# A change to a kernel

A Trainium2 kernel in raw Bass. Each change is traced through the code before it is run; then its result is given, and at the end why.

## The inputs

From the reference program:

~~~python
kernel_name = 'mk_gnn_preln_d4_gnn_r8_1b7988'
~~~

The reference program's inputs, by name, type and shape:

~~~text
x: float32 [6250, 128]
src: int32 [106250]
dst: int32 [106250]
edge_attr_128: float32 [106250, 128]
L0_gnn_W: float32 [128, 128]
L0_gnn_a: float32 [256]
L1_gnn_W1_w: float32 [128, 128]
L1_gnn_W1_b: float32 [128]
L1_gnn_W2_w: float32 [128, 128]
L1_gnn_W2_b: float32 [128]
L1_gnn_Watt_w: float32 [128, 128]
L1_gnn_Watt_b: float32 [128]
L1_gnn_a: float32 [256, 1]
L2_gnn_W_pre: float32 [128, 128]
L2_gnn_b_pre: float32 [128]
L2_gnn_W_conv: float32 [3, 128, 128]
L2_gnn_b_conv: float32 [3, 128]
L2_gnn_W_upd: float32 [3, 256, 128]
L2_gnn_b_upd: float32 [3, 128]
L3_gnn_W_f: float32 [384, 128]
L3_gnn_b_f: float32 [128]
L3_gnn_W_s: float32 [384, 128]
L3_gnn_b_s: float32 [128]
~~~

## The kernel

This version passes the check below. Parts that the changes do not touch are left out, as marked.

~~~python
from contextlib import ExitStack
import concourse.bass as bass
from concourse import mybir
F32 = mybir.dt.float32
BF16 = mybir.dt.bfloat16
I32 = mybir.dt.int32
ALU = mybir.AluOpType
ACT = mybir.ActivationFunctionType
AX = mybir.AxisListType
RMAX = bass.bass_isa.ReduceOp.max
P = 128
N = 6250
# ... lines 13 to 17 left out
BUCKETS = BLKS + 1
COLS = 832
LASTROW = E - (P - 1) * COLS
PADS = P * COLS - E
PADKEY = BLKS * P
U = 4
RING = 4
ARING = 10
TILES = 880
BATCHES = TILES // U
PITCH = TILES + 1
ROWS = -(-E // P)
CHUNKS = -(-TILES // P)
ONCE = ROWS * P - E
assert ROWS + BLKS - 1 <= TILES and ROWS + BLKS + PADS // P <= PITCH and BATCHES % RING == BATCHES % ARING == BUCKETS % 2 == 0
# ... lines 33 to 38 left out
BESIDE = (COLS // SU - 20, 4, 8, 8)
SLAB = NB * 131 + 36
W_ATT = 131
DB = 2
DBATCHES = NB // DB
def steps(eng, count, ring, lag, step, load=None):
    def peeled(s):
        if load is None:
            step(s, s % ring)
        else:
            step(s, s % ring, load.words(s, 1)[0] if load.lag <= s < count + load.lag else None)
    for s in range(ring):
        peeled(s)
    if count > ring:
        with eng.Fori(1, count // ring) as i:
            words = load.words(i * ring, ring) if load else None
            for r in range(ring):
                step(i * ring + r, r, *([words[r]] if load else []))
    for s in range(count, count + lag):
        peeled(s)
class BlockWords:
# ... lines 60 to 65 left out
    def blocks(self, word):
        return [self.nc.s_assert_within(
            self.eng.snap((word >> (8 * k)) & 63), 0, BLKS - 1,
            skip_runtime_bounds_check_because="a tile's block is counted over BLKS - 1 blocks") for k in range(U)]
def past(s, lag):
    return not isinstance(s, int) or s >= lag
def within(s, count):
    return not isinstance(s, int) or s < count
def hold_wait(eng, passed):
    eng.sem_inc(passed, 1)
def gnn(nc, io, out):
    with ExitStack() as ctx:
        def sb(name, shape, dt=F32):
            return ctx.enter_context(nc.sbuf_tensor(name, shape, dt))
# ... lines 80 to 94 left out
        rings = sb("rings", [P, RING * U * 3 * D])
        rows, rows2 = rings[:, 0:RING * U * 2 * D], rings[:, RING * U * 2 * D:]
# ... lines 97 to 108 left out
        by_src = {"idx": sb("src_idx", [P, TILES], I32), "lo": sb("src_lo", [P, TILES]),
                  "words": sb("src_words", [1, BATCHES], I32), "same": sb("src_same", [P, TILES])}
        by_dst = {"idx": sb("dst_idx", [P, TILES], I32), "lo": sb("dst_lo", [P, TILES]),
                  "words": sb("dst_words", [1, BATCHES], I32), "same": sb("dst_same", [P, TILES]),
                  "noloop": sb("dst_noloop", [P, TILES]), "edge": sb("dst_edge", [P, TILES], I32)}
        stage_idx = sb("stage_idx", [P, ARING, U], I32)
        stage_edge = sb("stage_edge", [P, RING, U], I32)
# ... lines 116 to 129 left out
        def constants():
            made = sem("c_made")
            with nc.Block() as block:
                @block.gpsimd
                def _(pool):
                    pool.memset(ident[:], 0.0).then_inc(made, 1)
                    pool.memset(tri[:], 1.0).then_inc(made, 1)
                    pool.iota(lane[:], pattern=[[1, P]], base=0, channel_multiplier=0,
                              allow_small_or_imprecise_dtypes=True).then_inc(made, 1)
                    pool.iota(lane_bf[:], pattern=[[1, P]], base=0, channel_multiplier=0,
                              allow_small_or_imprecise_dtypes=True).then_inc(made, 1)
                    pool.iota(part[:], pattern=[[0, 1]], base=0, channel_multiplier=1,
                              allow_small_or_imprecise_dtypes=True)
                    pool.wait_ge(made, 4)
                    pool.affine_select(out=ident[:], in_=ident[:], compare_op=ALU.not_equal, fill=1.0, base=0,
                                       pattern=[[-1, P]], channel_multiplier=1).then_inc(made, 1)
                    pool.affine_select(out=tri[:], in_=tri[:], compare_op=ALU.is_gt, fill=0.0, base=0,
                                       pattern=[[1, P]], channel_multiplier=-1).then_inc(made, 1)
# ... lines 148 to 154 left out
        def sort_views(home):
            work = slab_b
            col = lambda n: work[:, n * COLS:(n + 1) * COLS]
            return {"record": home[:, 0:COLS * REC].rearrange("p (c w) -> p c w", w=REC),
                    "slot": home[:, COLS * REC:COLS * (REC + 1)].bitcast(I32),
                    "key": col(0).bitcast(I32), "nbr": col(1).bitcast(I32), "blk": col(2), "mask": col(3),
                    "scan": col(4), "pos": col(5), "int": col(6).bitcast(I32), "int2": col(7).bitcast(I32),
                    "mask2": col(6), "scan2": col(7)}
        cnt = sb("cnt", [P, 64])
        base = sb("base", [P, 64])
# ... lines 165 to 168 left out
        row_of = sb("row_of", [P, 8])
        row_idx = sb("row_idx", [P, 8], I32)
        in_order = sb("in_order", [P, 1], I32)
        pick = sb("pick", [P, P])
        def place_edges(tag, key_in, nbr_in, home, table, order, with_loops, scatter_of=None):
            v = sort_views(home)
            loaded, ready, chain = sem(f"{tag}_loaded"), sem(f"{tag}_ready"), sem(f"{tag}_chain")
            counted, placed, summed = sem(f"{tag}_counted"), sem(f"{tag}_placed"), sem(f"{tag}_summed")
            picked = sem(f"{tag}_picked")
            cleared, masked, passed = sem(f"{tag}_cleared"), sem(f"{tag}_masked"), sem(f"{tag}_passed")
            listed, numbered = sem(f"{tag}_listed"), sem(f"{tag}_numbered")
            fill = rows[:, 0:TILES * REC]
            past_end, tile_no = slab_h[:, 0:CHUNKS * P], slab_h[:, 1024:1024 + CHUNKS * P]
            row_no = slab_h[0:1, 2048:2048 + TILES]
            nowhere = slab_h[0:1, 3072:3072 + P].bitcast(I32)
            last_i, last_f = slab_h[:, 3300:3301].bitcast(I32), slab_h[:, 3301:3302]
            with ExitStack() as local, nc.Block() as block:
                tot = local.enter_context(nc.psum_tensor(f"{tag}_tot", [P, 512], F32))
                bas = local.enter_context(nc.psum_tensor(f"{tag}_bas", [P, 512], F32))
                til = local.enter_context(nc.psum_tensor(f"{tag}_til", [P, 2, 512], F32))
                rno = local.enter_context(nc.psum_tensor(f"{tag}_rno", [P, 2, 512], F32))
                @block.sync
                def _(sp):
                    sp.wait_ge(ready, 1)
                    for dst, src in ((v["key"], key_in), (v["nbr"], nbr_in)):
                        sp.dma_start(dst[0:P - 1, :], src[0:(P - 1) * COLS].rearrange("(p c) -> p c", c=COLS)
                                     ).then_inc(loaded, 16)
                        sp.dma_start(dst[P - 1:P, 0:LASTROW],
                                     src[(P - 1) * COLS:E].rearrange("(p c) -> p c", p=1)).then_inc(loaded, 16)
                    if with_loops:
                        sp.dma_start(last_i[1:P, :], key_in[0:(P - 1) * COLS].rearrange("(p c) -> p c", c=COLS)
                                     [:, COLS - 1:COLS], allow_slow_non_contiguous=True).then_inc(loaded, 16)
                        whole = (ROWS - 1) * P
                        for half, ends in ((0, key_in), (P, nbr_in)):
                            sp.dma_start(pairs[0:ROWS - 1, half:half + P],
                                         ends[0:whole].rearrange("(r c) -> r c", c=P)).then_inc(listed, 16)
                        sp.dma_start(pairs[ROWS - 1:ROWS, ONCE:P], key_in[whole:E].rearrange("(p c) -> p c", p=1)
                                     ).then_inc(listed, 16)
                        sp.dma_start(pairs[ROWS - 1:ROWS, 0:ONCE], nowhere[:, 0:ONCE]).then_inc(listed, 16)
                        sp.dma_start(pairs[ROWS - 1:ROWS, P:2 * P], nbr_in[E - P:E].rearrange("(p c) -> p c", p=1)
                                     ).then_inc(listed, 16)
                        sp.dma_start(pairs[ROWS:ROWS + 1, 0:P], nowhere).then_inc(listed, 16)
# ... lines 211 to 223 stand in the diff
                @block.vector
                def _(dve):
                    count = [0]
                    def link(ins):
                        count[0] += 1
                        ins.then_inc(chain, 1)
                        dve.wait_ge(chain, count[0])
                    if with_loops:
                        dve.memset(last_i, 0)
                        dve.memset(nowhere, PADKEY)
                    dve.memset(v["key"], PADKEY)
                    dve.memset(v["nbr"], PADKEY).then_inc(ready, 1)
# ... lines 236 to 242 stand in the diff
                    link(dve.tensor_single_scalar(v["int"], v["key"], 7, ALU.logical_shift_right))
                    link(dve.tensor_copy(v["blk"], v["int"]))
                    link(dve.tensor_single_scalar(v["int2"], v["key"], P - 1, ALU.bitwise_and))
                    link(dve.tensor_scalar(v["scan"], v["blk"], float(BLKS), -1000.0, ALU.is_equal, ALU.mult))
                    link(dve.tensor_tensor(rec[:, :, 1], v["int2"], v["scan"], ALU.add))
                    link(dve.tensor_copy(rec[:, :, 0], v["nbr"]))
                    if with_loops:
                        link(dve.tensor_tensor(v["mask"], v["key"], v["nbr"], ALU.is_equal))
                        link(dve.scalar_tensor_tensor(rec[:, :, 2], v["mask"], -1000.0, rec[:, :, 1],
                                                      ALU.mult, ALU.add))
                        dve.wait_ge(placed, 1)
                        link(dve.tensor_scalar(rec[:, :, 3], v["int"], float(E - 1), None, ALU.min))
                    else:
                        link(dve.memset(rec[:, :, 2:4], 0.0))
                    if with_loops:
                        link(dve.tensor_tensor(v["scan"][:, 1:COLS], v["blk"][:, 0:COLS - 1], v["blk"][:, 1:COLS],
                                               ALU.is_gt))
                        link(dve.tensor_single_scalar(last_i, last_i, 7, ALU.logical_shift_right))
                        link(dve.tensor_copy(last_f, last_i))
                        link(dve.tensor_tensor(v["scan"][:, 0:1], last_f, v["blk"][:, 0:1], ALU.is_gt))
                        link(dve.tensor_reduce(bucket[:, 0:1], v["scan"], AX.X, ALU.add))
                    def count_step(s, r):
                        if past(s, 2):
                            dve.wait_ge(masked, s - 1)
                        dve.tensor_scalar(v[("mask", "pos")[r]], v["blk"], lane[:, bass.ds(s, 1)], 0.0,
                                          ALU.is_equal, ALU.add, accum_out=cnt[:, bass.ds(s, 1)]).then_inc(masked, 1)
                    steps(dve, BUCKETS, 2, 0, count_step)
                    dve.wait_ge(masked, BUCKETS)
                    link(dve.tensor_copy(cnt[:, BUCKETS:BUCKETS + 1], ones[:, 0:1]))
                    dve.tensor_copy(start[:, 3:4], ones[:, 0:1]).then_inc(counted, 1)
                    dve.wait_ge(summed, 1)
                    if with_loops:
                        link(dve.tensor_scalar(in_order[:, :], tot[:, 3:4], 0.0, None, ALU.is_equal))
                    number = lambda i: bucket[0:BUCKETS, i:i + 1]
                    dve.tensor_copy(number(1), tot[0:BUCKETS, 0:1]).then_inc(counted, 1)
                    dve.wait_ge(summed, 2)
                    link(dve.tensor_copy(number(2), tot[0:BUCKETS, 2:3]))
                    link(dve.tensor_tensor(number(3), number(2), number(1), ALU.add))
                    dve.tensor_copy(start_i[0:BUCKETS, 0:1], number(2))
                    link(dve.tensor_scalar(start_i[0:BUCKETS, 1:2], number(3), float(P - 1), None, ALU.add))
                    link(dve.tensor_single_scalar(start_i[0:BUCKETS, :], start_i[0:BUCKETS, :], 7,
                                                  ALU.logical_shift_right))
                    link(dve.tensor_copy(bucket[0:BUCKETS, 4:6], start_i[0:BUCKETS, :]))
                    link(dve.tensor_tensor(number(4), number(5), number(4), ALU.subtract))
                    link(dve.tensor_single_scalar(number(1), number(1), 0.0, ALU.is_gt))
                    if with_loops:
                        link(dve.tensor_scalar(number(5), number(5), float(P), None, ALU.mult))
                        link(dve.tensor_tensor(number(5), number(5), number(3), ALU.not_equal))
                        link(dve.tensor_tensor(number(5), number(5), number(1), ALU.mult))
                        link(dve.tensor_scalar(number(6), part[0:BUCKETS, :], float(BLKS - 1), float(2 * ROWS),
                                               ALU.is_equal, ALU.mult))
                        link(dve.tensor_tensor(number(6), number(6), number(5), ALU.subtract))
                    dve.tensor_tensor(start[0:BUCKETS, 0:1], number(4), number(1), ALU.mult).then_inc(counted, 1)
                    dve.wait_ge(summed, 3)
                    link(dve.tensor_copy(start[0:BUCKETS, 1:2], tot[0:BUCKETS, 1:2]))
                    link(dve.tensor_scalar(start[0:BUCKETS, 2:3], start[0:BUCKETS, 1:2], float(P), None, ALU.mult))
                    if with_loops:
                        link(dve.tensor_tensor(number(7), start[0:BUCKETS, 1:2], start[0:BUCKETS, 0:1], ALU.add))
                        dve.wait_ge(numbered, 2)
                        dve.tensor_scalar(past_end[0:BUCKETS, :], tile_no[0:BUCKETS, :], number(7), None, ALU.is_ge
                                          ).then_inc(counted, 1)
                        dve.wait_ge(summed, 4)
                        link(dve.tensor_tensor(row_of[:, 0:CHUNKS], row_of[:, 0:CHUNKS], tot[:, 8:8 + CHUNKS], ALU.add))
                        link(dve.tensor_scalar(row_idx[:, 0:CHUNKS], row_of[:, 0:CHUNKS], float(ROWS), None, ALU.min))
                        dve.tensor_tensor(row_no[:, 0:512], tile_no[0:1, 0:512], rno[0:1, 0, :], ALU.add)
                        link(dve.tensor_tensor(row_no[:, 512:TILES], tile_no[0:1, 512:TILES],
# ... lines 309 to 319 stand in the diff
                    dve.tensor_copy(tb[:, 0:512], til[:, 0, :])
                    link(dve.tensor_copy(tb[:, 512:TILES], til[:, 1, 0:TILES - 512]))
                    dve.memset(order["same"][:, 0:1], 0.0)
                    link(dve.tensor_tensor(order["same"][:, 1:TILES], tb[:, 1:TILES], tb[:, 0:TILES - 1],
                                           ALU.is_equal))
                    if with_loops:
                        link(dve.tensor_scalar(order["same"][:, :], order["same"][:, :], 1.0, -FAR,
                                               ALU.subtract, ALU.mult))
                    tbi = rows2[0:1, TILES:2 * TILES].bitcast(I32)
                    link(dve.tensor_copy(tbi, tb[0:1, :]))
                    quad = tbi.rearrange("p (b k) -> p b k", k=U)
                    link(dve.tensor_copy(order["words"][:, :], quad[:, :, 0]))
                    for k in range(1, U):
                        link(dve.tensor_single_scalar(quad[:, :, k], quad[:, :, k], 8 * k, ALU.logical_shift_left))
                        link(dve.tensor_tensor(order["words"][:, :], order["words"][:, :], quad[:, :, k],
                                               ALU.bitwise_or))
                    def place_pair(i):
                        done = i * 6 + BUCKETS
                        pair = [(i * 2 + u, v[("mask", "mask2")[u]], v[("scan", "scan2")[u]]) for u in range(2)]
                        for u, (b, mask, scan) in enumerate(pair):
                            if past(i, 1):
                                dve.wait_ge(masked, done - 1 + u)
                            dve.tensor_scalar(mask, v["blk"], lane[:, bass.ds(b, 1)], None, ALU.is_equal
                                              ).then_inc(masked, 1)
                        for u, (b, mask, scan) in enumerate(pair):
                            dve.wait_ge(masked, done + 1 + u)
                            dve.tensor_tensor_scan(scan, mask, mask, base[:, bass.ds(b, 1)],
                                                   ALU.add, ALU.max).then_inc(masked, 1)
                        for u, (b, mask, scan) in enumerate(pair):
                            dve.wait_ge(masked, done + 3 + 2 * u)
                            hold_wait(dve, passed)
                            dve.copy_predicated(v["pos"], mask.bitcast(I32), scan).then_inc(masked, 1)
                    place_pair(0)
                    with dve.Fori(1, BUCKETS // 2) as i:
                        place_pair(i)
                    dve.wait_ge(masked, 4 * BUCKETS)
                    link(dve.tensor_scalar(v["int"], v["pos"], -1.0, None, ALU.add))
                    link(dve.tensor_single_scalar(v["int2"], v["int"], P - 1, ALU.bitwise_and))
                    link(dve.tensor_single_scalar(v["int"], v["int"], 7, ALU.logical_shift_right))
                    link(dve.scalar_tensor_tensor(v["slot"], v["int2"], float(PITCH), v["int"], ALU.mult, ALU.add))
                @block.tensor
                def _(pe):
                    pe.wait_ge(counted, 1)
                    if with_loops:
                        pe.matmul(tot[:, 3:4], ones[:, :], bucket[:, 0:1], start=True, stop=True)
                    pe.matmul(tot[0:BUCKETS, 0:1], cnt[:, 0:BUCKETS], start[:, 3:4], start=True, stop=True
                              ).then_inc(summed, 1)
                    pe.wait_ge(counted, 2)
                    pe.matmul(tot[0:BUCKETS, 2:3], tri[0:BUCKETS, 0:BUCKETS], bucket[0:BUCKETS, 1:2],
                              start=True, stop=True).then_inc(summed, 1)
                    pe.wait_ge(counted, 3)
                    pe.matmul(tot[0:BUCKETS, 1:2], tri[0:BUCKETS, 0:BUCKETS], start[0:BUCKETS, 0:1],
                              start=True, stop=True).then_inc(summed, 1)
                    if with_loops:
                        pe.wait_ge(counted, 4)
                        for c in range(CHUNKS):
                            pe.matmul(tot[:, 8 + c:9 + c], past_end[0:BUCKETS, c * P:(c + 1) * P],
                                      bucket[0:BUCKETS, 6:7], start=True, stop=True)
                        weight_of = bucket[0:BUCKETS, 6:7].to_broadcast([BUCKETS, P])
                        pe.matmul(rno[:, 0, :], weight_of, past_end[0:BUCKETS, 0:512], start=True, stop=True)
                        pe.matmul(rno[:, 1, 0:TILES - 512], weight_of, past_end[0:BUCKETS, 512:TILES],
                                  start=True, stop=True).then_inc(summed, 1)
                    pe.wait_ge(counted, 5 if with_loops else 4)
# ... lines 383 to 388 stand in the diff
                    pe.matmul(til[:, 1, COLS - 512:TILES - 512], pk, v["mask"][0:BUCKETS, 0:TILES - COLS],
# ... lines 390 to 400 stand in the diff
                        pool.memset(pick[:], 1.0).then_inc(placed, 1)
                        pool.wait_ge(placed, 1)
                        pool.affine_select(out=pick[:], in_=pick[:], compare_op=ALU.not_equal, fill=0.0, base=0,
                                           pattern=[[0, P]], channel_multiplier=1).then_inc(picked, 1)
# ... lines 405 to 414 stand in the diff
        scatter_slot = sb("scatter_slot", [P, SR, SU], I32)
        def scatter(pool, tag, home, table, first=0, count=COLS // SU):
            v = sort_views(home)
            staged, passed = sem(f"{tag}_staged"), sem(f"{tag}_passed")
            sent = [sem(f"{tag}_sent{r}") for r in range(SR)]
            record = home[:, 0:COLS * REC]
            target = table[:, :].rearrange("p (t w) -> (p t) w", w=REC)
            def step(s, r):
                if past(s, SR):
                    pool.wait_ge(sent[r], ((s - r) // SR) * (16 * SU) if isinstance(s, int)
                                 else (s - r) * (16 * SU // SR))
                pool.tensor_copy(scatter_rec[:, r, :], record[:, bass.ds(s * (SU * REC) + first * SU * REC, SU * REC)])
                pool.tensor_copy(scatter_slot[:, r, :], v["slot"][:, bass.ds(s * SU + first * SU, SU)]
                                 ).then_inc(staged, 1)
                pool.wait_ge(staged, s + 1)
                hold_wait(pool, passed)
                for k in range(SU):
                    pool.indirect_dma_start(
                        out=target, out_offset=bass.IndirectOffsetOnAxis(ap=scatter_slot[:, r, k:k + 1], axis=0),
                        in_=scatter_rec[:, r, k * REC:(k + 1) * REC], in_offset=None).then_inc(sent[r], 16)
            steps(pool, count, SR, 0, step)
            for r in range(SR):
                pool.wait_ge(sent[r], 16 * SU * (count // SR))
        def beside(block, program):
            if program:
                block.gpsimd(program)
        def is_in_order(eng):
            return nc.values_load_multi_w_load_instructions(
                in_order[0:1, 0:1], engines=[eng.engine], min_val=0, max_val=1,
                skip_runtime_bounds_check_because="it is the outcome of a comparison")[1][0]
        def load_source_order():
            got, rowed, widened, turned, named = (sem(f"ls_{n}") for n in ("got", "rowed", "widened", "turned", "named"))
            raw = slab_b[:, 0:TILES * REC]
            words = raw.rearrange("p (t w) -> p t w", w=REC)
            row_ints = slab_h[:, 0:CHUNKS * 2 * P].bitcast(I32)
            row_floats = slab_h[:, CHUNKS * 2 * P:CHUNKS * 4 * P]
            nbr = slab_h[:, CHUNKS * 4 * P:CHUNKS * 4 * P + TILES]
            loop = slab_h[:, CHUNKS * 4 * P + TILES:CHUNKS * 4 * P + 2 * TILES]
            tile_block = rows2[:, 0:TILES]
            with ExitStack() as local, nc.Block() as block:
                ends = [local.enter_context(nc.psum_tensor(f"ls_end{i}", [P, 1024], F32)) for i in range(2)]
                @block.sync
                def _(sp):
                    sp.dma_start(raw, sorted_src[:, 0:TILES * REC]).then_inc(got, 16)
                @block.gpsimd
                def _(pool):
# ... lines 461 to 463 left out
                    with pool.Else():
                        for c in range(CHUNKS):
# ... lines 466 to 470 left out
                def _(pe):
                    ordered = is_in_order(pe)
                    with pe.If(ordered == 1):
                        pe.wait_ge(widened, 1)
                        for c in range(CHUNKS):
# ... lines 476 to 480 left out
                def _(dve):
# ... lines 482 to 485 left out
                    with dve.If(ordered == 1):
                        dve.wait_ge(rowed, 16 * CHUNKS)
                        dve.tensor_copy(row_floats, row_ints).then_inc(widened, 1)
                        dve.wait_ge(turned, 1)
                        dve.tensor_copy(by_dst["idx"][:, :], ends[1][:, 0:TILES])
                        dve.tensor_copy(nbr, ends[1][:, 0:TILES])
                        dve.scalar_tensor_tensor(by_dst["lo"][:, :], tile_block, -float(P), ends[0][:, 0:TILES],
                                                 ALU.mult, ALU.add).then_inc(named, 1)
                        dve.wait_ge(named, 1)
                        dve.tensor_tensor(loop, ends[0][:, 0:TILES], nbr, ALU.is_equal).then_inc(named, 1)
                        dve.wait_ge(named, 2)
                        dve.scalar_tensor_tensor(by_dst["noloop"][:, :], loop, -1000.0, by_dst["lo"][:, :],
                                                 ALU.mult, ALU.add)
        def load_destination_order():
            got = sem("ld_got")
            raw = slab_b[:, 0:TILES * REC]
            words = raw.rearrange("p (t w) -> p t w", w=REC)
            with nc.Block() as block:
                @block.sync
                def _(sp):
                    ordered = is_in_order(sp)
                    with sp.If(ordered == 0):
                        sp.dma_start(raw, sorted_dst[:, 0:TILES * REC]).then_inc(got, 16)
# ... lines 509 to 517 left out
        def load_weights(pool_program=None):
# ... lines 519 to 526 left out
            with ExitStack() as local, nc.Block() as block:
# ... lines 528 to 561 left out
                def _(dve):
# ... lines 563 to 572 left out
                    for n in range(3):
                        dve.tensor_copy(weights[f"agg{n}"][:, :], ps[2 + n][:, 0:D])
                        dve.tensor_tensor(biases[f"u{n}"][:, :], ps[2 + n][:, D:2 * D], biases[f"u{n}"][:, :],
                                          ALU.add)
        def norm(tag, pool_program=None):
# ... lines 578 to 581 left out
            with nc.Block() as block:
                beside(block, pool_program)
                @block.vector
                def _(dve):
# ... lines 586 to 590 left out
                    link(dve.tensor_reduce(mean, x_v, AX.X, ALU.add))
# ... lines 592 to 594 left out
                    link(dve.tensor_reduce(var, sq, AX.X, ALU.add))
                    link(dve.tensor_scalar(var, var, 1.0 / D, 1e-5, ALU.mult, ALU.add))
# ... lines 597 to 604 left out
        def dense(tag, sources, mats, bias, width, target=None, target2=None, table=None, relu=False,
# ... lines 606 to 616 left out
            with ExitStack() as local, nc.Block() as block:
# ... lines 618 to 621 left out
                def _(act):
                    def step(s, r):
                        if within(s, DBATCHES):
# ... lines 625 to 637 left out
                def _(pe):
                    def step(s, r):
                        if within(s, DBATCHES):
# ... lines 641 to 659 left out
                def _(dve):
                    def step(q, r):
# ... lines 662 to 667 left out
                        for dst, at, w in halves:
                            if bias is None:
                                last = dve.tensor_copy(dst, op[r][:, :, at:at + w])
                            else:
                                last = dve.tensor_tensor(dst, op[r][:, :, at:at + w],
                                                         bias[:, at:at + w].unsqueeze(1).to_broadcast([P, DB, w]),
                                                         ALU.add)
# ... lines 675 to 678 left out
                        if own_column is not None:
                            last = dve.tensor_tensor(own[:, bass.ds(q * DB, DB)], op[r][:, :, own_column],
                                                     bias[:, own_column:own_column + 1].to_broadcast([P, DB]),
                                                     ALU.add)
# ... lines 683 to 695 left out
        def gathers(pool, tag, sources, freed, ring=RING):
            staged, passed = sem(f"{tag}_staged"), sem(f"{tag}_passed")
            def step(s, r):
                if past(s, ring):
                    pool.wait_ge(freed, s - (ring - 1))
# ... lines 701 to 710 left out
            steps(pool, BATCHES, ring, 0, step)
        def arrived(eng, got, s, r, per):
            ring = len(got)
            eng.wait_ge(got[r], (s // ring + 1) * per if isinstance(s, int) else (s - r) // ring * per + per)
        def attention(tag, table, order, own, sums, floor_at_zero, maxima=None):
# ... lines 716 to 720 left out
            ring = rings[:, 0:ARING * U * W_ATT].rearrange("p (r k f) -> p r k f", r=ARING, k=U)
# ... lines 722 to 726 left out
            mask = [tiles4(work(U * P // 2).bitcast(BF16)) for _ in range(2)]
# ... lines 728 to 735 left out
            op0 = ALU.mult if floor_at_zero else ALU.add
            lanes_bf = lane_bf[:].unsqueeze(1).to_broadcast([P, U, P])
            K = 4
            with ExitStack() as local, nc.Block() as block:
# ... lines 740 to 744 left out
                def _(pool):
                    gathers(pool, tag, [(table, order["idx"], stage_idx, ring, got)], mixed, ARING)
                @block.vector
                def _(dve):
# ... lines 749 to 754 left out
                    def step(s, rr, word):
                        r = rr % 2
                        block_of = load.blocks(word) if past(s, 4) else None
                        if within(s, BATCHES):
# ... lines 759 to 761 left out
                            dve.tensor_tensor(mask[r], lanes_bf, lo, ALU.not_equal).then_inc(mask_ready, 1)
                        if past(s, 4):
                            dve.wait_ge(mixed, s - 3)
                        def merge(k):
# ... lines 766 to 773 left out
                            dve.scalar_tensor_tensor(acc, acc, decay[(rr - 4) % 5][:, k:k + 1],
                                                     op[r][:, k, 0:D + 1], ALU.mult, ALU.add).then_inc(merged, 1)
                        if not (past(s, 1) and within(s, BATCHES + 1)):
# ... lines 777 to 787 left out
                        for k in range(U):
                            last = dve.tensor_tensor_reduce(
                                out=score[c][:, k, :], in0=xp[c][:, k, :], in1=score[c][:, k, :], scale=1.0,
                                scalar=FLOOR, op0=ALU.add, op1=ALU.max, accum_out=top[c][:, k:k + 1])
# ... lines 792 to 808 left out
                    steps(dve, BATCHES, ARING, 4, step, load)
                @block.tensor
                def _(pe):
                    load = BlockWords(nc, pe, order["words"], 0)
                    def step(s, rr, word):
                        r = rr % 2
                        if within(s, BATCHES):
# ... lines 816 to 820 left out
                            for k in range(U):
                                pe.matmul(xp[r][:, k, :], mask[r][:, k, :], far_bf[:], start=True, stop=False)
                                pe.matmul(xp[r][:, k, :], ring[:, rr, k, D + 1:D + 2].to_broadcast([P, P]),
# ... lines 824 to 828 left out
                        if past(s, 2) and within(s, BATCHES + 2):
# ... lines 830 to 836 left out
                        if past(s, 3):
# ... lines 838 to 841 left out
                            for k in range(U):
                                last = pe.matmul(op[c][:, k, 0:D + 1], prob_t[c][:, k, :],
                                                 ring[:, (rr - 3) % ARING, k, 0:D + 1], start=True, stop=True)
                            last.then_inc(mixed, 1)
                    steps(pe, BATCHES, ARING, 3, step, load)
                @block.scalar
                def _(act):
                    def step(s, rr):
                        r = rr % 2
                        if within(s, BATCHES):
# ... lines 852 to 855 left out
                        if past(s, 1) and within(s, BATCHES + 1):
# ... lines 857 to 874 left out
                    steps(act, BATCHES, ARING, 2, step)
        def spread(tag, table, sums):
            hot_ready, mixed, merged, cleared = (sem(f"{tag}_{n}") for n in ("hot", "mixed", "merged", "cleared"))
            ring = rows[:, 0:RING * U * D].rearrange("p (r k f) -> p r k f", r=RING, k=U)
            hot = [rows2[:, r * U * P:(r + 1) * U * P].rearrange("p (k e) -> p k e", k=U) for r in range(2)]
            with ExitStack() as local, nc.Block() as block:
                op = [local.enter_context(nc.psum_tensor(f"{tag}_o{r}", [P, U, D], F32)) for r in range(2)]
                got = [sem(f"{tag}_got{r}") for r in range(RING)]
                @block.gpsimd
                def _(pool):
                    gathers(pool, tag, [(table, by_dst["idx"], stage_idx, ring, got)], mixed)
                @block.vector
                def _(dve):
# ... lines 888 to 890 left out
                    def step(s, r, word):
# ... lines 892 to 895 left out
                        for k in range(U):
                            if within(s, BATCHES):
# ... lines 898 to 902 left out
                            if past(s, 2):
# ... lines 904 to 906 left out
                                dve.tensor_tensor(acc, acc, op[r][:, k, :], ALU.add).then_inc(merged, 1)
                    steps(dve, BATCHES, RING, 2, step, load)
                @block.tensor
                def _(pe):
                    def step(s, r4):
                        r = r4 % 2
                        pe.wait_ge(hot_ready, s + 1)
                        arrived(pe, got, s, r4, 16 * U)
                        if past(s, 2):
                            pe.wait_ge(merged, (s - 1) * U)
                        for k in range(U):
                            last = pe.matmul(op[r][:, k, :], hot[r][:, k, :], ring[:, r4, k, :], start=True, stop=True)
                        last.then_inc(mixed, 1)
                    steps(pe, BATCHES, RING, 0, step)
        def gated(tag, table, edge_rows, own_gate, own_core, sums):
            hot_ready, turned, copied, joined = (sem(f"{tag}_{n}") for n in ("hot", "turned", "copied", "joined"))
            projected = sem(f"{tag}_projected")
            logged, split, gate_ready, sent = (sem(f"{tag}_{n}") for n in ("logged", "split", "gate", "sent"))
            mixed, merged, cleared, chain = (sem(f"{tag}_{n}") for n in ("mixed", "merged", "cleared", "chain"))
            ring = rows[:, :].rearrange("p (r k f) -> p r k f", r=RING, k=U)
            ering = rows2[:, :].rearrange("p (r k f) -> p r k f", r=RING, k=U)
            home = slab_h
            lanes = lambda a: a[:].unsqueeze(1).to_broadcast([P, U, P])
            pos = [0]
            def work(n):
                pos[0] += n
                assert pos[0] <= SLAB
                return home[:, pos[0] - n:pos[0]]
# ... lines 935 to 942 left out
            with ExitStack() as local, nc.Block() as block:
                tp = [local.enter_context(nc.psum_tensor(f"{tag}_t{r}", [P, U, P], F32)) for r in range(2)]
                zp = [local.enter_context(nc.psum_tensor(f"{tag}_z{r}", [P, U, 2 * D], F32)) for r in range(2)]
                op = [local.enter_context(nc.psum_tensor(f"{tag}_o{r}", [P, U, D], F32)) for r in range(2)]
                got, edge_got = ([sem(f"{tag}_{what}{r}") for r in range(RING)] for what in ("got", "edge_got"))
                @block.gpsimd
                def _(pool):
                    from_table = (table, by_dst["idx"], stage_idx, ring, got)
                    from_edges = (edge_rows, by_dst["edge"], stage_edge, ering, edge_got)
                    ordered = is_in_order(pool)
                    with pool.If(ordered == 0):
                        gathers(pool, tag, [from_table, from_edges], joined)
                    with pool.Else():
                        gathers(pool, tag + "o", [from_table], joined)
                @block.sync
                def _(sp):
                    def step(s, r):
                        if past(s, RING):
                            sp.wait_ge(joined, s - (RING - 1))
                        first = nc.values_load_multi_w_load_instructions(
                            by_dst["edge"][0:1, bass.ds(s * U, U)], engines=[sp.engine], min_val=0, max_val=E - P,
                            skip_runtime_bounds_check_because="the first edges are clamped to E - P")[1]
                        for k in range(U):
                            sp.dma_start(ering[:, r, k, :], edge_rows[bass.ds(first[k], P), :]
                                         ).then_inc(edge_got[r], 16)
                    ordered = is_in_order(sp)
                    with sp.If(ordered == 1):
                        steps(sp, BATCHES, RING, 0, step)
                @block.vector
                def _(dve):
                    dve.memset(sums, 0.0).then_inc(cleared, 1)
                    dve.wait_ge(cleared, 1)
                    load = BlockWords(nc, dve, by_dst["words"], 4)
                    def step(s, r4, word):
                        r = r4 % 2
                        block_of = load.blocks(word) if past(s, 4) else None
                        if within(s, BATCHES):
                            numbers = by_dst["lo"][:, bass.ds(s * U, U)].unsqueeze(2).to_broadcast([P, U, P])
                            if past(s, 2):
# ... lines 982 to 987 stand in the diff
                            dve.scalar_tensor_tensor(gate[c], zp[c][:, :, 0:D], 0.0, soft[c][:, :, 0:D],
# ... lines 989 to 999 stand in the diff
                            for k in tiles if past(s, 4) else ():
                                acc = sums[:, bass.ds(block_of[k], 1), :].rearrange("p b f -> p (b f)")
                                dve.wait_ge(merged, (s - 4) * U + k)
                                dve.tensor_tensor(acc, acc, op[r][:, k, :], ALU.add).then_inc(merged, 1)
                        merge(0)
                        if past(s, 3) and within(s, BATCHES + 3):
                            q, c = s - 3, 1 - r
                            numbers = by_dst["lo"][:, bass.ds(q * U, U)].unsqueeze(2).to_broadcast([P, U, P])
                            dve.tensor_tensor(hot[c], lanes(lane), numbers, ALU.is_equal)
                            merge(1, 2)
                            dve.wait_ge(gate_ready, q + 1)
                            dve.wait_ge(split, q + 1)
                            dve.tensor_tensor(core[c], core[c], gate[c], ALU.mult).then_inc(sent, 1)
                        else:
                            merge(1, 2)
                        merge(3)
                    steps(dve, BATCHES, RING, 4, step, load)
                @block.tensor
                def _(pe):
                    load = BlockWords(nc, pe, by_dst["words"], 1)
                    def step(s, r4, word):
                        r = r4 % 2
                        if within(s, BATCHES):
                            pe.wait_ge(hot_ready, s + 1)
                            arrived(pe, got, s, r4, 16 * U)
                            arrived(pe, edge_got, s, r4, 16 * U)
                            if past(s, 1):
                                pe.wait_ge(copied, s)
                            for k in range(U):
                                pe.matmul(tp[0][:, k, :], hot_bf[r][:, k, :], ident_bf[:], start=True, stop=True)
                                last = pe.transpose(tp[1][:, k, :], ering[:, r4, k, :], ident[:])
                            last.then_inc(turned, 1)
                        if past(s, 1) and within(s, BATCHES + 1):
# ... lines 1033 to 1037 left out
                            for k in range(U):
                                pe.matmul(zp[c][:, k, :], edge_t[c][:, k, :], weights["edge"][:, :],
                                          start=True, stop=False)
                                for half, own in ((0, own_gate), (D, own_core)):
                                    last = pe.matmul(
                                        zp[c][:, k, half:half + D], hot_t[c][:, k, :],
                                        own[:, bass.ds(block_of[k], 1), :].rearrange("p b f -> p (b f)"),
                                        start=False, stop=(half > 0))
                            last.then_inc(projected, 1)
# ... lines 1047 to 1055 left out
                    steps(pe, BATCHES, RING, 3, step, load)
                @block.scalar
                def _(act):
                    act.preload_act_table_set("natural_log_exp_and_others")
                    def step(s, r4):
                        r = r4 % 2
                        if within(s, BATCHES):
                            act.wait_ge(turned, s + 1)
                            if past(s, 2):
                                act.wait_ge(projected, s - 1)
# ... lines 1066 to 1071 left out
                        if past(s, 2) and within(s, BATCHES + 2):
                            q = s - 2
                            act.wait_ge(joined, q + 1)
                            if past(s, 4):
                                act.wait_ge(mixed, q - 1)
                            act.activation(soft[r], zp[r][:], ACT.Abs).then_inc(chain, 1)
# ... lines 1078 to 1081 left out
                    steps(act, BATCHES, RING, 3, step)
# ... lines 1083 to 1118 left out
        def finish0(dve, link):
            link(dve.tensor_scalar(node[:, 0, :], weight, 0.0, None, ALU.is_equal))
            link(dve.tensor_tensor(node[:, 1, :], weight, node[:, 0, :], ALU.add))
            link(dve.reciprocal(node[:, 2, :], node[:, 1, :]))
            link(dve.tensor_tensor(message, message, spread_out(node[:, 2, :]), ALU.mult))
            link(dve.tensor_tensor(live(x_v), live(x_v), message, ALU.add))
# ... lines 1125 to 1131 left out
        def finish1(dve, link):
# ... lines 1133 to 1137 left out
            link(dve.tensor_scalar(node[:, 3, :], node[:, 3, :], 1e-9, None, ALU.add))
# ... lines 1139 to 1165 left out
        def finish1b(dve, link):
            link(dve.tensor_tensor(message, message, live(h_v), ALU.add))
            link(dve.tensor_tensor(message, message, live(prod_w), ALU.add))
            link(dve.scalar_tensor_tensor(message, message, SLOPE, message, ALU.mult, ALU.max))
            link(dve.tensor_tensor(live(x_v), live(x_v), message, ALU.add))
# ... lines 1171 to 1180 left out
        by_node("f2", lambda dve, link: link(dve.tensor_tensor(x_v, x_v, state, ALU.add)))
# ... lines 1182 to 1186 left out
        by_node("f3", lambda dve, link: link(dve.tensor_tensor(x_v, x_v, h_v, ALU.add)))
        gated("g3", tab3, io["edge"], own_gate, own_core, sums2)
        written, summed3 = sem("written"), sem("summed3")
        with nc.Block() as block:
            @block.vector
            def _(dve):
                dve.tensor_tensor(x_v, x_v, sums2, ALU.add).then_inc(summed3, 1)
# ... lines 1194 to 1229 left out
~~~

## The check

Each version is built for the chip and then run in the instruction-level simulator with its race detector on. The run must end, and the outputs must be finite and agree with the reference within bounds. A version can fail by a data race, a semaphore race, a deadlock, NaN or inf, wrong values, a read of memory that it has not written, or a refusal by the build. The simulator fills memory that was never written with NaN and refuses most reads of bytes that still belong to an earlier tile.

## Change 1, to the kernel above

~~~diff
--- before.py
+++ after.py
@@ -211,13 +211,12 @@
                         sp.dma_start(pairs[ROWS:ROWS + 1, P:2 * P], nbr_in[0:P].rearrange("(p c) -> p c", p=1)
                                      ).then_inc(listed, 16)
                         sp.wait_ge(listed, 7 * 16)
-                    else:
                         sp.wait_ge(ready, 3)
                         sp.dma_start(x_v[:, 0:BLKS - 1, :],
                                      io["x"][0:(BLKS - 1) * P, :].rearrange("(b p) f -> p b f", p=P)
                                      ).then_inc(listed, 16)
                         sp.dma_start(x_v[0:TAIL, BLKS - 1, :], io["x"][(BLKS - 1) * P:N, :]).then_inc(listed, 16)
-                        sp.wait_ge(listed, 32)
+                        sp.wait_ge(listed, 9 * 16)
                     sp.wait_ge(ready, 2)
                     sp.dma_start(table[:, 0:TILES * REC], fill).then_inc(cleared, 16)
                     sp.wait_ge(cleared, 16)
@@ -236,7 +235,7 @@
                     f = fill.rearrange("p (t w) -> p t w", w=REC)
                     link(dve.memset(f, 0.0))
                     dve.memset(f[:, :, 1:3], -1.0).then_inc(ready, 1)
-                    if not with_loops:
+                    if with_loops:
                         dve.memset(slab_x[:], 0.0).then_inc(ready, 1)
                     dve.wait_ge(loaded, 80 if with_loops else 64)
                     rec = v["record"]
@@ -309,11 +308,11 @@
                                                rno[0:1, 1, 0:TILES - 512], ALU.add))
                         link(dve.tensor_scalar(order["edge"][0:1, :], row_no, float(P), float(E - P),
                                                ALU.mult, ALU.min))
-                    dve.wait_ge(placed, 2)
-                    dve.tensor_scalar(v["pos"][0:BUCKETS, 0:COLS], v["scan"][0:BUCKETS, 0:COLS],
+                    dve.wait_ge(numbered, 2)
+                    dve.tensor_scalar(v["pos"][0:BUCKETS, 0:COLS], tile_no[0:BUCKETS, 0:COLS],
                                       start[0:BUCKETS, 1:2], None, ALU.is_ge)
-                    dve.tensor_scalar(v["mask"][0:BUCKETS, 0:TILES - COLS], v["scan"][0:BUCKETS, 0:TILES - COLS],
-                                      float(COLS), start[0:BUCKETS, 1:2], ALU.add, ALU.is_ge).then_inc(counted, 1)
+                    dve.tensor_scalar(v["mask"][0:BUCKETS, 0:TILES - COLS], tile_no[0:BUCKETS, COLS:TILES],
+                                      start[0:BUCKETS, 1:2], None, ALU.is_ge).then_inc(counted, 1)
                     dve.wait_ge(summed, 5 if with_loops else 4)
                     link(dve.tensor_copy(base[:, 0:BUCKETS], bas[:, 0:BUCKETS]))
                     tb = rows2[:, 0:TILES]
@@ -383,6 +382,8 @@
                     pe.matmul(bas[:, 0:BUCKETS], tri[:, :], cnt[:, 0:BUCKETS], start=True, stop=False)
                     pe.matmul(bas[:, 0:BUCKETS], start[0:BUCKETS, 2:3].to_broadcast([BUCKETS, P]),
                               ident[0:BUCKETS, 0:BUCKETS], start=False, stop=True)
+                    if not with_loops:
+                        pe.wait_ge(picked, 2)
                     pk = pick[0:BUCKETS, :]
                     pe.matmul(til[:, 0, :], pk, v["pos"][0:BUCKETS, 0:512], start=True, stop=True)
                     pe.matmul(til[:, 1, 0:COLS - 512], pk, v["pos"][0:BUCKETS, 512:COLS], start=True, stop=True)
@@ -390,11 +391,11 @@
                               start=True, stop=True).then_inc(summed, 1)
                 @block.gpsimd
                 def _(pool):
+                    pool.iota(row_of[:, :], pattern=[[P, 8]], base=0, channel_multiplier=1,
+                              allow_small_or_imprecise_dtypes=True).then_inc(numbered, 1)
+                    pool.iota(tile_no, pattern=[[1, CHUNKS * P]], base=0, channel_multiplier=0,
+                              allow_small_or_imprecise_dtypes=True).then_inc(numbered, 1)
                     if with_loops:
-                        pool.iota(row_of[:, :], pattern=[[P, 8]], base=0, channel_multiplier=1,
-                                  allow_small_or_imprecise_dtypes=True).then_inc(numbered, 1)
-                        pool.iota(tile_no, pattern=[[1, CHUNKS * P]], base=0, channel_multiplier=0,
-                                  allow_small_or_imprecise_dtypes=True).then_inc(numbered, 1)
                         pool.wait_ge(chain, 3)
                         pool.iota(v["int"], pattern=[[1, COLS]], base=0, channel_multiplier=COLS).then_inc(placed, 1)
                     else:
@@ -405,10 +406,6 @@
                         pool.wait_ge(picked, 1)
                         pool.affine_select(out=pick[:], in_=pick[:], compare_op=ALU.not_equal, fill=0.0, base=-BLKS,
                                            pattern=[[0, P]], channel_multiplier=1).then_inc(picked, 1)
-                        pool.wait_ge(picked, 2)
-                    pool.wait_ge(summed, 1)
-                    pool.iota(v["scan"], pattern=[[1, COLS]], base=0, channel_multiplier=0,
-                              allow_small_or_imprecise_dtypes=True).then_inc(placed, 1)
                     if scatter_of:
                         scatter(pool, *scatter_of)
         scatter_rec = sb("scatter_rec", [P, SR, SU * REC])
@@ -982,6 +979,11 @@
                                 dve.wait_ge(turned, s - 1)
                             dve.tensor_tensor(hot_bf[r], lanes(lane_bf), numbers, ALU.is_equal
                                               ).then_inc(hot_ready, 1)
+                        if past(s, 2) and within(s, BATCHES + 2):
+                            q = s - 2
+                            dve.wait_ge(projected, q + 1)
+                            dve.tensor_tensor(zp[r][:], zp[r][:], ring[:, (r4 - 2) % RING, :, :], ALU.add
+                                              ).then_inc(joined, 1)
                         if past(s, 3) and within(s, BATCHES + 3):
                             q, c = s - 3, 1 - r
                             dve.wait_ge(logged, q + 1)
@@ -989,11 +991,6 @@
                                                      ALU.min, ALU.subtract)
                             dve.scalar_tensor_tensor(core[c], zp[c][:, :, D:2 * D], 0.0, soft[c][:, :, D:2 * D],
                                                      ALU.max, ALU.add).then_inc(split, 1)
-                        if past(s, 2) and within(s, BATCHES + 2):
-                            q = s - 2
-                            dve.wait_ge(projected, q + 1)
-                            dve.tensor_tensor(zp[r][:], zp[r][:], ring[:, (r4 - 2) % RING, :, :], ALU.add
-                                              ).then_inc(joined, 1)
                         if past(s, 4):
                             dve.wait_ge(mixed, s - 3)
                         def merge(*tiles):
~~~

### Trace

1. The hunks, in order.
   - SP: the two `x_v` loads move from the `not with_loops` pass to the `with_loops` pass. The final `listed` target becomes 144.
   - DVE: `memset(slab_x)` with `ready` +1 moves the same way.
   - DVE: the two tile compares read `tile_no` (in `slab_h`) instead of `v["scan"]`, and wait on `numbered` 2 instead of `placed` 2.
   - PE: `wait_ge(picked, 2)` is added when `not with_loops`.
   - Pool: both `numbered` iotas run in both passes.
   - Pool: the waits on `picked` 2 and `summed` 1 and the `v["scan"]` iota go.
   - `gated`, DVE: the add on `zp[r]` (`joined`) moves ahead of the gate/core pair (`split`).

2. Which pass comes first? `pick` is written only under `not with_loops`, yet both passes use `pk = pick[0:BUCKETS, :]`. So the source pass (no loops) runs first and the loops pass second. The calls themselves are left out. Only the second pass can have an earlier home to name in `scatter_of`.

3. SP counts in the loops pass. The `listed` increments are 2 (the halves), key tail, `nowhere` 0:ONCE, nbr tail, and two for row ROWS, which makes 7. `wait_ge(listed, 7 * 16)` needs all seven, and nothing later is in flight then. Two more DMAs bring it to 144, met only by all nine. No partial completion can fill either count.

4. `ready` in the loops pass: `memset(v["nbr"])` gives 1, `memset(f[:, :, 1:3])` gives 2, `memset(slab_x[:])` gives 3. SP waits 1, then 3, then 2, all reachable. DVE's next wait is `loaded` 80, which is five DMAs that SP issued before waiting on `ready` 3, so there is no cycle. In the no-loops pass the values reach 2 and SP asks for 1 and 2. The loads overwrite the zeros only after the memset has completed, so the tail rows stay zero.

5. Does `slab_x` collide with a home or the running scatter? The earlier version filled `slab_x` in the first pass while that pass wrote its records to its home, so the source home is not `slab_x`. `x_v` then had to survive the second pass, so the destination home is not `slab_x` either. The second-pass scatter reads the source home's record and slot only. A reader of `x_v` between the passes would sit in left-out lines; none is printed.

6. Is `slab_h` free in the first pass? `tile_no` is columns 1024 to 1919. A home takes 832*5 = 4160 columns if REC is 4, so a home in `slab_h` would be overwritten. The loops pass already used `past_end` (0:896), `tile_no` and `nowhere` in `slab_h` while `scatter(pool, *scatter_of)` read the source home. Therefore the source home is not `slab_h`. `work = slab_b` and `fill` in `rows` are elsewhere too. This closes.

7. The compares. CHUNKS is 7, so `tile_no` has 896 columns. `tile_no[0:BUCKETS, 0:COLS]` holds 0..831, and `tile_no[..., COLS:TILES]` holds 832..879 in 48 columns, which matches `v["mask"][..., 0:48]`. The old form added 832 to 0..47 and gave the same numbers. Each iota adds 1 to `numbered`, so 2 requires both. Scalar `start[0:BUCKETS, 1:2]` is written under `link`. All operands are SBUF starting at partition 0, with `None` as the second scalar, a form used elsewhere here.

8. What did the removed `placed` 2 wait carry? It ordered the Pool write of `v["scan"]` before DVE's read. Pool no longer writes `scan`, and DVE's own uses of it are linked or ordered by `masked`. In the loops pass `placed` reaches 1 and `wait_ge(placed, 1)` is met. In the other pass `pick`'s memset raises it to 1 and Pool waits for 1. DVE writes of `v["pos"]` and `v["mask"]` follow `wait_ge(masked, BUCKETS)`.

9. It also carried `pick` readiness to PE, through Pool's `picked` 2 wait. The new `pe.wait_ge(picked, 2)` stands before `pk` is read. The first `affine_select` gives 1 and the second, issued after `wait_ge(picked, 1)`, gives 2. Pool needs nothing from PE there. The second pass starts in another Block; `pick` has by then been waited on by PE, and DVE continued on `summed`.

10. Without the `summed` 1 wait the scatter may start sooner. It reads the source home and writes its own table and staging. Pool's `iota(v["int"])` still waits `chain` 3: fill memset, shift, `blk` copy. DVE reads it after `placed` 1. The earlier scatter touches no `slab_b` column, since `v["slot"]` is in `home`.

11. `gated`, first trips. At s=2, DVE waits `projected` 1 and adds on `zp[0]`, so `joined` is 1. At s=3, tile 1 is added on `zp[1]` (`projected` 2, `joined` 2), then `logged` 1 and gate/core on `zp[0]`, so `split` is 1. Can `projected` 2 depend on `split` 1? PE writes tile 1 into `zp[1]`, whose earlier user does not exist.

12. A middle trip, s=10: the add is tile 8 (`projected` 9), the gate tile 7 (`logged` 8). Tile 8's projection reuses the slot of tile 6, whose `split` or `sent` came at DVE step 9. PE's slot wait is in left-out lines; by parity the need is tile 6, not tile 7. Copies for tile 8 come at ACT step 8, and tile 7's Abs at ACT step 9 waits `joined` 8, raised at DVE step 9. PE step 8's mix concerns tile 5, sent at DVE step 8. No edge points back into step 10's gate.

13. Does the earlier `joined` expose `soft`? `joined` 9 and `mixed` 7 allow Abs of tile 8 into `soft[0]`, last read for tile 6 at PE step 9. The gate of tile 7 reads `soft[1]`; Abs of tile 9 there needs `joined` 10, issued at step 11 after it. This closes.

14. Bank overlap: the Trainium skill's PSUM page says two engines in one bank × quadrant at once collide. ACT now reads `zp[r]` while DVE reads `zp[1 - r]`. With D=128, each zp is 4*256*4 = 4096 bytes, two whole banks, so they are disjoint. The sum of tp 2, zp 4 and op 2 is 8 banks, unchanged.

15. Last trips: BATCHES is 220. The add runs to s=221 (tile 219, `projected` 220), the gate to s=222 (`logged` 220). Ring freeing by `joined` happens no later than before.

16. Weighing: no fault is found. The riskiest new access is the first-pass `tile_no` in `slab_h`; it is closed by the loops pass using that scratch beside the source scatter, and by `dve.wait_ge(numbered, 2)`. Remaining doubt lies in left-out call sites and the hidden PE and ACT waits. The forecast is a pass.

Verdict before the run: it passes the check (chance of passing: 87 in 100).

### Result

The version passed the check.

## Why change 1 passed

A near version failed with a data race:

~~~text
RaceCondition: Single-core race (core 0)
READ(pick) without proper synchronization with prior op WRITE(pick) which is Pool instruction #17, but this READ is only synchronized with Pool instructions through #14.
Prior Instruction I-296 :  PL TensorScalarAffineSelect wait:S[ps_picked]>=1 out=[dt.float32@pick_set:[[128, 128], [1, 128]]] in=[R[Pool_zero], dt.float32@pick_set:[[128, 128], [1, 128]]] base=-49 pattern=[[0, 128]] channel_multiplier=1 compare_op=AluOpType.not_equal fill_value=nan  update:S[ps_picked]++1
[cut]
~~~

From that version to this one:

~~~diff
--- before.py
+++ after.py
@@ -383,4 +383,6 @@
                     pe.matmul(bas[:, 0:BUCKETS], start[0:BUCKETS, 2:3].to_broadcast([BUCKETS, P]),
                               ident[0:BUCKETS, 0:BUCKETS], start=False, stop=True)
+                    if not with_loops:
+                        pe.wait_ge(picked, 2)
                     pk = pick[0:BUCKETS, :]
                     pe.matmul(til[:, 0, :], pk, v["pos"][0:BUCKETS, 0:512], start=True, stop=True)
@@ -405,5 +407,4 @@
                         pool.affine_select(out=pick[:], in_=pick[:], compare_op=ALU.not_equal, fill=0.0, base=-BLKS,
                                            pattern=[[0, P]], channel_multiplier=1).then_inc(picked, 1)
-                        pool.wait_ge(picked, 2)
                     if scatter_of:
                         scatter(pool, *scatter_of)
~~~

The weakest place is `pick`. Before the change, Pool passed `wait_ge(picked, 2)`, then issued the `v["scan"]` iota with `placed` +1. DVE waited for `placed` 2 before raising `counted`, and PE waited on `counted`. That chain brought both `affine_select` writes to PE.

The change deletes the iota, and DVE waits on `numbered` 2 instead. Both `numbered` iotas stand before `pick`'s memset and selects in Pool's order, so `counted` no longer says anything about `pick`. The new `pe.wait_ge(picked, 2)`, placed before `pk` is read, restores the edge. Each select adds 1, and the second is issued after `wait_ge(picked, 1)`, so 2 needs both.

The near version lacked that PE wait and kept Pool's own `pool.wait_ge(picked, 2)`, which tells PE nothing. Its message names the second select (Pool #17, `base=-49`, waiting `S[ps_picked]>=1`) and a READ of `pick` synchronized only through Pool #14. The reader is likely the first `til` matmul; the message as cut does not print it.

The rule is that a reader on another engine needs a semaphore path from the write's completion. The Trainium skill's architecture page states that engines synchronize only through semaphores, and the message enforces it. The loops pass does not rewrite `pick`, and PE has already waited by then.

The trace in hindsight. The forecast was right. Step 9 decided it: it listed what the removed `placed` wait carried, traced it to `picked` 2, and closed it with the added PE wait. The recounts hold: 7 then 9 `listed` DMAs (112, 144), 5 `loaded` DMAs (80), 48 columns from 832 to 879, tiles 8 and 7 at s=10, and 8 PSUM banks.

Steps 5 and 6 infer the homes from left-out calls, and step 12 rests partly on left-out PE and ACT waits. The pass settles those doubts for the simulator's run, not for a chip. Step 16 ranked `tile_no` in `slab_h` as riskiest, while the near version's failure lay at `pick`, already closed in step 9.

To carry over. When a change removes an instruction whose increment ended a chain of waits, list every earlier write that the chain carried to other engines, and check that each remote reader still has a path of waits from that write; a wait left on the writer's engine does not serve the reader unless a later increment passes it on to the reader.
